# Two masked graph-attention layers with residuals and normalisation over 32 graphs

A Trainium2 kernel in raw Bass, and a series of changes to it. Each change is traced through the code, then its result is given.

The kernel runs 32 graphs through an eight-head attention layer and then a four-head one, numbering the work 0 to 63 and handling it in software-pipelined iterations, partly peeled and partly in two `Fori` loops with two iterations per trip. PE makes projections, scores, transposes and products; ACT and DVE split the transposes and the query, key and value projections into an fp16 high and low part; Pool builds masks, norm scalars and biases; SP issues all copies. Projection chunks follow the `plan` tables: each gets running counts that set its `work_ps` bank and the values that `work_done`, `work_hi_done` and `work_read` must reach. The split queries and keys land in `qk_hi` and `qk_lo`, and SP's `stack` copies them into `qk_stack` and `k_swap`, with `stacked` telling PE and ACT when the copies are complete. LAYER0 results stay in `mid`, the second layer's input.

## The inputs

The reference program's inputs, by name, type and shape:

~~~text
x: float32 [32, 256, 256]
adj: bool [32, 256, 256]
L0_gnn_gamma: float32 [256]
L0_gnn_beta: float32 [256]
L0_gnn_w_qkv: float32 [1536, 256]
L0_gnn_w_out: float32 [256, 512]
L0_gnn_b_out: float32 [256]
L1_gnn_Wq: float32 [256, 256]
L1_gnn_Wk: float32 [256, 256]
L1_gnn_Wv: float32 [256, 256]
L1_gnn_Wo: float32 [256, 256]
L1_gnn_bo: float32 [256]
~~~

## The kernel

This version passes the check below.

~~~python
from contextlib import ExitStack
import concourse.bass as bass
from concourse import mybir
F32 = mybir.dt.float32
F16 = mybir.dt.float16
U8 = mybir.dt.uint8
ALU = mybir.AluOpType
ACT = mybir.ActivationFunctionType
P = 128
GRAPHS, NODES, EMB = 32, 256, 256
HD = 64
NT = NODES // P
ET = EMB // P
VW = HD + 1
SCALE = HD ** -0.5
BIG = 3.0e38
WSCALE = 64.0
EPS = 1e-5
DMA = 16
INPUT_T, QK, V, ATTN_T, OUT = "input_t", "qk", "v", "attn_t", "out"
ALL = 2 * GRAPHS
FIRST_J, LAST_J = -3, ALL + 1
PEEL = 4
class Layer:
    def __init__(self, index, heads, heads_before, plan):
        self.index, self.heads, self.pairs, self.inner, self.plan = index, heads, heads // 2, heads * HD, plan
        self.first = index * GRAPHS
        self.head_base = heads_before - self.first * heads
LAYER0 = Layer(0, 8, 0,
               [(0, QK, 0, 1), (1, QK, 1, 1), (2, QK, 2, 1), (3, QK, 3, 1), (3, ATTN_T, 0, -1),
                (4, V, 0, 1), (4, ATTN_T, 1, -1), (5, INPUT_T, 0, 2), (6, OUT, 0, -1), (7, V, 1, 1)])
LAYER1 = Layer(1, 4, 8 * GRAPHS,
               [(0, QK, 0, 2), (1, V, 0, 1), (1, INPUT_T, 0, 3), (2, ATTN_T, 0, -1), (2, QK, 1, 2),
                (3, OUT, 0, -1)])
LAYERS = (LAYER0, LAYER1)
TRANSITION = {GRAPHS - 1: [(0, QK, 0, 1), (1, QK, 1, 1), (2, INPUT_T, 0, 2), (3, ATTN_T, 0, -1),
                           (3, ATTN_T, 1, -1), (4, V, 0, 1), (5, OUT, 0, -1), (6, QK, 0, 2), (7, QK, 1, 2),
                           (7, INPUT_T, 0, 3)],
              GRAPHS: [(0, QK, 0, 2), (1, V, 0, 1), (1, INPUT_T, 0, 3), (2, ATTN_T, 0, -1), (2, ATTN_T, 1, -1),
                       (2, QK, 1, 2), (3, OUT, 0, -1)]}
class Iteration:
    def __init__(self, i, u, layer=None):
        self.i, self.u, self.j = i, u, 2 * i + u
        self.fixed = isinstance(self.j, int)
        self.layer = layer or LAYERS[self.j >= GRAPHS]
    def plan(self):
        return TRANSITION.get(self.j, self.layer.plan) if self.fixed else self.layer.plan
    def before(self):
        return iteration_of(self.j - 1) if self.fixed else Iteration(self.i, self.u - 1, self.layer)
def iteration_of(j):
    return Iteration(j // 2, j % 2)
class Graph:
    def __init__(self, it, t):
        self.it, self.t = it, t
        t += it.u
        self.n, self.turn, self.par = 2 * it.i + t, it.i + t // 2, t % 2
        self.live = not it.fixed or 0 <= self.n < ALL
        self.layer = LAYERS[self.n >= GRAPHS] if it.fixed else it.layer
        self.index = self.n - self.layer.first
    def head(self, h):
        return self.n * self.layer.heads + self.layer.head_base + h
    def pair(self, p):
        return self.n * self.layer.pairs + self.layer.head_base // 2 + p
    def after(self, t):
        return Graph(self.it, self.t + t)
    def is_number(self, n):
        return self.it.fixed and self.n == n
def chunk_order():
    order = [(kind, index, it.j + shift) for it in map(iteration_of, range(FIRST_J, LAST_J + 1))
             for _, kind, index, shift in it.plan() if 0 <= it.j + shift < ALL]
    split = [key for key in order if key[0] != OUT]
    return {key: n for n, key in enumerate(order)}, {key: n for n, key in enumerate(split)}
PLACE, SPLIT_PLACE = chunk_order()
def place(kind, index, graph, places=PLACE):
    if graph.it.fixed:
        return places.get((kind, index, graph.n), -1)
    ly, steady = graph.layer, graph.layer.first + 8
    each = places[kind, index, steady + 1] - places[kind, index, steady]
    return each * (graph.n - steady) + places[kind, index, steady]
def through(kind, index, graph):
    return place(kind, index, graph) + 1
class Chunk:
    def __init__(self, it, step, kind, index, shift):
        self.step, self.kind, self.index, self.graph = step, kind, index, Graph(it, shift)
        self.count = place(kind, index, self.graph)
        self.split = place(kind, index, self.graph, SPLIT_PLACE) if kind != OUT else None
        known = self.graph.n if it.fixed else it.layer.first + 8
        self.bank = PLACE.get((kind, index, known), 0) % 2
def chunks(it, step):
    found = [Chunk(it, *entry) for entry in it.plan() if entry[0] == step]
    return [c for c in found if c.graph.live]
def chunks_before(it, step):
    return chunks(it, step - 1) if step else chunks(it.before(), it.before().layer.heads - 1)
def due(count):
    return not isinstance(count, int) or count > 0
def over_graphs(eng, iteration):
    for j in range(FIRST_J, PEEL):
        iteration(iteration_of(j))
    for layer in LAYERS:
        last = layer.first + GRAPHS
        with eng.Fori((layer.first + PEEL) // 2, (last - PEEL) // 2) as i:
            iteration(Iteration(i, 0, layer))
            iteration(Iteration(i, 1, layer))
        for j in range(last - PEEL, min(last + PEEL - 1, LAST_J) + 1):
            iteration(iteration_of(j))
def build(nc, x, adj, gamma, beta, wqkv0, wo0, bo0, wq1, wk1, wv1, wo1, bo1, out):
    with ExitStack() as ctx:
        def sb(name, shape, dtype=F32):
            return ctx.enter_context(nc.sbuf_tensor(name, shape, dtype))
        def psum(name):
            return ctx.enter_context(nc.psum_tensor(name, [P, 512], F32))
        def sem(name):
            return ctx.enter_context(nc.semaphore(name))
        score_ps = [psum(f"score_ps{b}") for b in range(2)]
        probT_ps = [psum(f"probT_ps{b}") for b in range(2)]
        value_ps = [psum(f"value_ps{b}") for b in range(2)]
        work_ps = [psum(f"work_ps{b}") for b in range(2)]
        ident = sb("ident", [P, P])
        eps_t = sb("eps_t", [P, NT])
        minus_half = sb("minus_half", [P, NT])
        minus_one = sb("minus_one", [P, NT])
        gamma_b = sb("gamma_b", [P, EMB])
        beta_b = sb("beta_b", [P, EMB])
        mid = sb("mid", [P, GRAPHS, NT, EMB])
        x_in = [sb(f"x_in{b}", [P, NT, EMB]) for b in range(2)]
        x_res = [sb(f"x_res{b}", [P, NT, EMB]) for b in range(2)]
        adj_in = [sb(f"adj_in{b}", [P, NT, NODES], U8) for b in range(2)]
        mask = [sb(f"mask{b}", [P, NT, NODES]) for b in range(2)]
        normed = sb("normed", [P, NT, EMB])
        scaled = sb("scaled", [P, NT, EMB])
        h_in = [sb(f"h_in{b}", [P, NT, EMB]) for b in range(2)]
        hT_hi = [sb(f"hT_hi{b}", [P, ET, NODES], F16) for b in range(2)]
        hT_lo = [sb(f"hT_lo{b}", [P, ET, NODES], F16) for b in range(2)]
        qk_hi = sb("qk_hi", [P, 4, 2 * NODES], F16)
        qk_lo = sb("qk_lo", [P, 4, 2 * NODES], F16)
        qk_stack = [sb(f"qk_stack{b}", [P, 2, 4, 2 * NODES], F16) for b in range(2)]
        k_swap = [sb(f"k_swap{b}", [P, 2, 4, NODES], F16) for b in range(2)]
        v_hi = [sb(f"v_hi{b}", [P, NT, 8, VW], F16) for b in range(2)]
        v_lo = [sb(f"v_lo{b}", [P, NT, 8, HD], F16) for b in range(2)]
        low_max = sb("low_max", [P, 2, NT])
        prob = [sb(f"prob{b}", [P, NT, NODES]) for b in range(2)]
        probT_hi = [sb(f"probT_hi{b}", [P, NT, NODES], F16) for b in range(2)]
        probT_lo = [sb(f"probT_lo{b}", [P, NT, NODES], F16) for b in range(2)]
        inv_sum = sb("inv_sum", [P, 2, NT, 2])
        attn = [sb(f"attn{b}", [P, NT, 8 * HD]) for b in range(2)]
        attnT_hi = sb("attnT_hi", [P, NT, 4, P], F16)
        attnT_lo = sb("attnT_lo", [P, NT, 4, P], F16)
        y = [sb(f"y{b}", [P, NT, EMB]) for b in range(2)]
        y_out = [sb(f"y_out{b}", [P, NT, EMB]) for b in range(2)]
        class Stats:
            def __init__(self, name):
                self.parts = sb(f"{name}_parts", [P, NT, 6])
                self.mv = sb(f"{name}_mv", [P, NT, 2])
                self.vpe = sb(f"{name}_vpe", [P, NT])
                self.rstd = sb(f"{name}_rstd", [P, NT])
                self.mr = sb(f"{name}_mr", [P, NT])
                self.nmr = sb(f"{name}_nmr", [P, NT])
        class Norm:
            def __init__(self, name, stats):
                self.stats = stats
                self.bn_done = sem(f"{name}_bn_done")
                self.mv_done = sem(f"{name}_mv_done")
                self.vpe_done = sem(f"{name}_vpe_done")
                self.rstd_done = sem(f"{name}_rstd_done")
                self.mr_done = sem(f"{name}_mr_done")
                self.nmr_done = sem(f"{name}_nmr_done")
        class Weights:
            def __init__(self, ly):
                self.w_hi = sb(f"w_hi{ly.index}", [P, ET, 3 * ly.inner], F16)
                self.w_lo = sb(f"w_lo{ly.index}", [P, ET, 3 * ly.inner], F16)
                self.wo_hi = sb(f"wo_hi{ly.index}", [P, ly.pairs, EMB], F16)
                self.wo_lo = sb(f"wo_lo{ly.index}", [P, ly.pairs, EMB], F16)
                self.bias = sb(f"bias{ly.index}", [P, EMB])
        x_loaded = [sem(f"x_loaded{b}") for b in range(2)]
        adj_loaded = [sem(f"adj_loaded{b}") for b in range(2)]
        res_loaded = [sem(f"res_loaded{b}") for b in range(2)]
        stored = [sem(f"stored{b}") for b in range(2)]
        stacked = [[sem(f"stacked{b}_{half}") for half in range(2)] for b in range(2)]
        x_norm = Norm("x", Stats("x_stats"))
        y_norm = Norm("y", Stats("y_stats"))
        x_normed, x_scaled, h_ready = sem("x_normed"), sem("x_scaled"), sem("h_ready")
        res_ready = sem("res_ready")
        mask_raw = sem("mask_raw")
        mask_ready = sem("mask_ready")
        finished = sem("finished")
        work_done, work_hi_done, work_read = sem("work_done"), sem("work_hi_done"), sem("work_read")
        scores_done, masked, probs = sem("scores_done"), sem("masked"), sem("probs")
        probT_done, probT_hi_done, probT_lo_done = sem("probT_done"), sem("probT_hi_done"), sem("probT_lo_done")
        values_done = sem("values_done")
        inv_done, attn_done = sem("inv_done"), sem("attn_done")
        qk_weights_loaded, v_weights_loaded = sem("qk_weights_loaded"), sem("v_weights_loaded")
        out_weights_loaded, weights1_loaded = sem("out_weights_loaded"), sem("weights1_loaded")
        affine_loaded, biases_loaded = sem("affine_loaded"), sem("biases_loaded")
        weights_hi, weights_lo = sem("weights_hi"), sem("weights_lo")
        zeroed, constants = sem("zeroed"), sem("constants")
        sp_passed, pool_passed, dve_passed = sem("sp_passed"), sem("pool_passed"), sem("dve_passed")
        weights = [Weights(ly) for ly in LAYERS]
        w0, w1 = weights
        stage0 = mid[:, 20:26].rearrange("p g t e -> p (g t e)").rearrange("p (c n) -> p c n", c=ET)
        stage_o0 = mid[:, 26:28].rearrange("p g t e -> p (g t) e")
        stage1 = mid[:, 28:31].rearrange("p g t e -> p (g t e)").rearrange("p (c n) -> p c n", c=ET)
        stage_o1 = mid[:, 31:32].rearrange("p g t e -> p (g t) e")
        def of_role(array, ly, k):
            return array[:, :, 0:2 * ly.inner].rearrange("p c (r k n) -> p c r k n", k=2, n=P)[:, :, :, k, :]
        def of_pair(array, p):
            return array[:, :, 2 * P * p:2 * P * (p + 1)]
        def of_values(array, ly):
            return array[:, :, 2 * ly.inner:]
        pieces = [(qk_weights_loaded, 2 * ET * DMA, of_pair(stage0, p), of_pair(w0.w_hi, p), of_pair(w0.w_lo, p))
                  for p in range(LAYER0.pairs)]
        pieces += [(v_weights_loaded, DMA, of_values(stage0, LAYER0), of_values(w0.w_hi, LAYER0),
                    of_values(w0.w_lo, LAYER0)),
                   (out_weights_loaded, DMA, stage_o0, w0.wo_hi[:, :, :], w0.wo_lo[:, :, :]),
                   (weights1_loaded, (2 * ET + 2) * DMA, stage1, w1.w_hi[:, :, :], w1.w_lo[:, :, :]),
                   (weights1_loaded, (2 * ET + 2) * DMA, stage_o1, w1.wo_hi[:, :, :], w1.wo_lo[:, :, :])]
        V_PIECE, OUT_PIECE = LAYER0.pairs, LAYER0.pairs + 1
        split_after = {(-2, 4): pieces[:V_PIECE], (-2, 7): pieces[V_PIECE:OUT_PIECE + 1],
                       (-1, 7): pieces[OUT_PIECE + 1:]}
        def pieces_after(it, step):
            return split_after.get((it.j, step), []) if it.fixed else []
        def normed_inputs(it):
            shifts = {-2: [2, 3], -1: []}.get(it.j, [2]) if it.fixed else [2]
            found = [(Graph(it, t), n == 1) for n, t in enumerate(shifts)]
            return [(g, second) for g, second in found if g.live and g.layer is LAYER0]
        def nodes_of(array, g):
            return array[bass.ds(g.index, 1)].rearrange("g (t p) c -> p (g t) c", p=P)
        def mid_of(g):
            return mid[:, bass.ds(g.index, 1)].rearrange("p g t e -> p (g t) e")
        def in_two(ps):
            return ps[:, :].rearrange("p (c n) -> p c n", c=2)
        def in_four(ps):
            return ps[:, :].rearrange("p (r n) -> p r n", n=P)
        def by_head(ps):
            return ps[:, :].rearrange("p (h d) -> p h d", d=HD)
        def qk_place(g, pair):
            return pair + (LAYER1.pairs * g.par if g.layer is LAYER1 else 0)
        def v_dest(tile, c):
            flat = tile[:, :, :, :].rearrange("p t h d -> p (t h) d")
            return flat[:, 8 * c:8 * c + 8, 0:HD]
        def v_head(ly, tile, kt, head, width):
            flat = tile[:, :, :, :].rearrange("p t h d -> p (t h) d")
            return flat[:, kt * ly.heads + head, 0:width]
        def attnT_dest(tile, c):
            flat = tile[:, :, :, :].rearrange("p t r n -> p (t r) n")
            return flat[:, 4 * c:4 * c + 4, :]
        def attnT_block(ly, tile, t, pair):
            flat = tile[:, :, :, :].rearrange("p t r n -> p (t r) n")
            return flat[:, t * ly.pairs + pair, :]
        FINISH_STEP, INPUT_NORM_STEP = 2, 3
        block = ctx.enter_context(nc.Block())
        @block.sync
        def _(sp):
            by_row = "(c p) n -> p c n"
            def load_input(g):
                if g.after(-2).layer is LAYER0:
                    if due(g.n - 1):
                        sp.wait_ge(x_normed, g.n - 1)
                else:
                    sp.wait_ge(work_done, through(INPUT_T, 0, g.after(-2)))
                if g.layer is LAYER0:
                    src = nodes_of(x, g)
                else:
                    if g.it.fixed and g.index < GRAPHS:
                        sp.wait_ge(stored[g.par], DMA * (g.index // 2 + 1))
                    src = mid_of(g)
                sp.dma_start(x_in[g.par][:, :, :], src).then_inc(x_loaded[g.par], DMA)
            def stack(g):
                sp.wait_ge(work_read, through(QK, g.layer.pairs - 1, g))
                sp.sem_inc(sp_passed, 1)
                if due(g.after(-1).head(0)):
                    sp.wait_ge(scores_done, g.after(-1).head(0))
                    sp.sem_inc(sp_passed, 1)
                for half in range(2):
                    rows, to = slice(HD * half, HD * half + HD), slice(0, g.layer.pairs)
                    at = slice(qk_place(g, 0), qk_place(g, g.layer.pairs))
                    both, swap = qk_stack[g.par][:, half, to, :], k_swap[g.par][:, half, to, :]
                    for dst, src in ((both[0:HD], qk_hi[rows, at, :]),
                                     (both[HD:P], qk_lo[rows, at, :]),
                                     (swap[0:HD], qk_lo[rows, at, NODES:2 * NODES]),
                                     (swap[HD:P], qk_hi[rows, at, NODES:2 * NODES])):
                        sp.dma_start(dst, src).then_inc(stacked[g.par][half], DMA)
            def iteration(it):
                if it.fixed:
                    shifts = [] if it.j < -1 else [3] if it.j < GRAPHS - 1 else [3, 4] if it.j < GRAPHS else [4]
                else:
                    shifts = [3 + it.layer.index]
                for t in shifts:
                    if Graph(it, t).live:
                        load_input(Graph(it, t))
                g = Graph(it, 2)
                if g.live:
                    if due(g.n - 1):
                        sp.wait_ge(mask_raw if g.after(-2).layer is LAYER0 else mask_ready, g.n - 1)
                        sp.sem_inc(sp_passed, 1)
                    sp.dma_start(adj_in[g.par][:, :, :], nodes_of(adj, g)).then_inc(adj_loaded[g.par], DMA)
                g = Graph(it, 0)
                if g.live:
                    if due(g.n - 1):
                        sp.wait_ge(work_read, through(OUT, 0, g.after(-2)))
                    src = nodes_of(x, g) if g.layer is LAYER0 else mid_of(g)
                    sp.dma_start(x_res[g.par][:, :, :], src).then_inc(res_loaded[g.par], DMA)
                projected = [Graph(it, t) for _, kind, index, t in it.plan()
                             if kind == QK and index == Graph(it, t).layer.pairs - 1 and Graph(it, t).live]
                for g in projected[:1]:
                    stack(g)
                g = Graph(it, -2)
                if g.live:
                    if g.is_number(0):
                        sp.wait_ge(weights_lo, len(pieces))
                    sp.wait_ge(finished, g.n + 1)
                    dst = mid_of(g) if g.layer is LAYER0 else nodes_of(out, g)
                    sp.dma_start(dst, y_out[g.par][:, :, :]).then_inc(stored[g.par], DMA)
                for g in projected[1:]:
                    stack(g)
                if it.fixed and it.j == GRAPHS + PEEL - 1:
                    for b in range(2):
                        sp.wait_ge(stored[b], DMA * GRAPHS // 2)
            load_input(Graph(iteration_of(0), 0))
            for k in range(2):
                rows = wqkv0[:, k * LAYER0.inner:(k + 1) * LAYER0.inner]
                for e in range(ET):
                    sp.dma_start(of_role(stage0, LAYER0, k)[:, e],
                                 rows[e * P:(e + 1) * P].rearrange("p (r n) -> p r n", n=P)).then_inc(
                                     qk_weights_loaded, DMA)
            for tile, row in ((gamma_b, gamma), (beta_b, beta)):
                sp.dma_start(tile[:, :], row.partition_broadcast(P)).then_inc(affine_loaded, DMA)
            load_input(Graph(iteration_of(0), 1))
            sp.dma_start(of_values(stage0, LAYER0), wqkv0[:, 2 * LAYER0.inner:].rearrange(by_row, p=P)).then_inc(
                v_weights_loaded, DMA)
            sp.dma_start(stage_o0, wo0.rearrange(by_row, p=P)).then_inc(out_weights_loaded, DMA)
            for tile, row in ((w0.bias, bo0), (w1.bias, bo1)):
                sp.dma_start(tile[:, :], row.partition_broadcast(P)).then_inc(biases_loaded, DMA)
            for k, w in enumerate((wq1, wk1)):
                for e in range(ET):
                    sp.dma_start(of_role(stage1, LAYER1, k)[:, e],
                                 w[e * P:(e + 1) * P].rearrange("p (r n) -> p r n", n=P)).then_inc(weights1_loaded, DMA)
            sp.dma_start(of_values(stage1, LAYER1), wv1.rearrange(by_row, p=P)).then_inc(weights1_loaded, DMA)
            sp.dma_start(stage_o1, wo1.rearrange(by_row, p=P)).then_inc(weights1_loaded, DMA)
            over_graphs(sp, iteration)
            for b in range(2):
                sp.wait_ge(stored[b], DMA * GRAPHS)
        @block.gpsimd
        def _(pool):
            nc.gpsimd.memset(ident[:, :], 0.0).then_inc(zeroed, 1)
            pool.wait_ge(zeroed, 1)
            nc.gpsimd.affine_select(out=ident[:, :], in_=ident[:, :], compare_op=ALU.not_equal, fill=1.0, base=0,
                                    pattern=[[-1, P]], channel_multiplier=1).then_inc(constants, 1)
            nc.gpsimd.memset(eps_t[:, :], EPS).then_inc(constants, 1)
            nc.gpsimd.memset(minus_half[:, :], -0.5).then_inc(constants, 1)
            nc.gpsimd.memset(minus_one[:, :], -1.0).then_inc(constants, 1)
            for b in range(2):
                nc.gpsimd.memset(v_hi[b][:, :, :, HD:VW], 1.0).then_inc(constants, 1)
            pool.wait_ge(constants, 6)
            def normaliser(norm, count):
                st = norm.stats
                nc.gpsimd.tensor_tensor(st.vpe[:, :], st.mv[:, :, 1], eps_t[:, :], ALU.add).then_inc(norm.vpe_done, 1)
                pool.wait_ge(norm.vpe_done, count)
                nc.gpsimd.tensor_tensor(st.rstd[:, :], st.vpe[:, :], minus_half[:, :],
                                        ALU.pow).then_inc(norm.rstd_done, 1)
                pool.wait_ge(norm.rstd_done, count)
                nc.gpsimd.tensor_tensor(st.mr[:, :], st.mv[:, :, 0], st.rstd[:, :],
                                        ALU.mult).then_inc(norm.mr_done, 1)
                pool.wait_ge(norm.mr_done, count)
                nc.gpsimd.tensor_tensor(st.nmr[:, :], st.mr[:, :], minus_one[:, :],
                                        ALU.mult).then_inc(norm.nmr_done, 1)
            def wide(row):
                return row[:, :].unsqueeze(1).broadcast_to([P, NT, EMB])
            def iteration(it):
                g = Graph(it, 1)
                if g.live:
                    pool.wait_ge(adj_loaded[g.par], DMA * (g.turn + 1))
                    if due(g.after(-1).head(0)):
                        pool.wait_ge(masked, g.after(-1).head(0))
                    pool.sem_inc(pool_passed, 1)
                    nc.gpsimd.tensor_scalar(mask[g.par][:, :, :], adj_in[g.par][:, :, :], BIG, BIG,
                                            ALU.mult, ALU.subtract).then_inc(
                                                mask_raw if g.layer is LAYER0 else mask_ready, 1)
                    if g.layer is LAYER0:
                        pool.wait_ge(mask_raw, g.n + 1)
                        pool.sem_inc(pool_passed, 1)
                        nc.gpsimd.affine_select(out=mask[g.par][:, :, :], in_=mask[g.par][:, :, :],
                                                compare_op=ALU.not_equal, fill=0.0, base=0,
                                                pattern=[[P, NT], [-1, NODES]],
                                                channel_multiplier=1).then_inc(mask_ready, 1)
                g = Graph(it, -2)
                if g.live:
                    pool.wait_ge(y_norm.mv_done, g.n + 1)
                    if due(g.n):
                        pool.wait_ge(finished, g.n)
                    normaliser(y_norm, g.n + 1)
                g = Graph(it, 0)
                if g.live:
                    if g.is_number(0):
                        pool.wait_ge(biases_loaded, 2 * DMA)
                    pool.wait_ge(res_loaded[g.par], DMA * (g.turn + 1))
                    nc.gpsimd.tensor_tensor(x_res[g.par][:, :, :], x_res[g.par][:, :, :],
                                            wide(weights[g.layer.index].bias), ALU.add).then_inc(res_ready, 1)
                for g, _ in normed_inputs(it):
                    pool.wait_ge(x_norm.mv_done, g.n + 1)
                    if due(g.n):
                        pool.wait_ge(x_normed, g.n)
                    normaliser(x_norm, g.n + 1)
                    if g.is_number(0):
                        pool.wait_ge(affine_loaded, 2 * DMA)
                    pool.wait_ge(x_normed, g.n + 1)
                    nc.gpsimd.tensor_tensor(scaled[:, :, :], normed[:, :, :], wide(gamma_b),
                                            ALU.mult).then_inc(x_scaled, 1)
                    pool.wait_ge(x_scaled, g.n + 1)
                    if due(g.n - 1):
                        pool.wait_ge(work_done, through(INPUT_T, 0, g.after(-2)))
                    nc.gpsimd.tensor_tensor(h_in[g.par][:, :, :], scaled[:, :, :], wide(beta_b),
                                            ALU.add).then_inc(h_ready, 1)
            over_graphs(pool, iteration)
        @block.scalar
        def _(act):
            def high_part(c):
                g, ps = c.graph, work_ps[c.bank]
                act.wait_ge(work_done, c.count + 1)
                if c.kind == INPUT_T:
                    e = nc.scalar.activation(hT_hi[g.par][:, :, :], in_two(ps), ACT.Copy)
                elif c.kind == QK:
                    old = g.after(-1 if g.layer is LAYER0 or g.is_number(GRAPHS) else -2)
                    if c.index == 0 and due(old.turn + 1):
                        for half in range(2):
                            act.wait_ge(stacked[old.par][half], 4 * DMA * (old.turn + 1))
                    e = nc.scalar.activation(qk_hi[:, qk_place(g, c.index), :], ps[:, :], ACT.Copy, scale=1 / WSCALE)
                elif c.kind == V:
                    if due(g.after(-1).head(0)):
                        act.wait_ge(values_done, g.after(-1).head(0))
                    e = nc.scalar.activation(v_dest(v_hi[g.par], c.index), by_head(ps), ACT.Copy,
                                             scale=1 / WSCALE)
                else:
                    e = nc.scalar.activation(attnT_dest(attnT_hi, c.index), in_four(ps), ACT.Copy)
                e.then_inc(work_hi_done, 1)
            def iteration(it):
                g, last, older = (Graph(it, t) for t in (0, -1, -2))
                for h in range(it.layer.heads):
                    b = h % 2
                    for c in chunks_before(it, h):
                        if c.kind != OUT:
                            high_part(c)
                    gt = g if h >= 1 else last
                    if gt.live:
                        n = g.head(h) - 1
                        act.wait_ge(probT_done, n + 1)
                        if due(n - 1):
                            act.wait_ge(values_done, n - 1)
                        nc.scalar.activation(probT_hi[1 - b][:, :, :], in_two(probT_ps[1 - b]),
                                             ACT.Copy).then_inc(probT_hi_done, 1)
                    if g.live:
                        n = g.head(h)
                        act.wait_ge(masked, n + 1)
                        if due(n - 1):
                            act.wait_ge(probT_done, n - 1)
                        for qt in range(NT):
                            e = nc.scalar.activation(prob[b][:, qt, :],
                                                     score_ps[b][:, qt * NODES:(qt + 1) * NODES],
                                                     ACT.Exp, bias=low_max[:, b, qt:qt + 1], scale=-1.0)
                        e.then_inc(probs, 1)
                    if h == FINISH_STEP and older.live:
                        act.wait_ge(y_norm.nmr_done, older.n + 1)
                        if due(older.turn):
                            act.wait_ge(stored[older.par], DMA * older.turn)
                        for t in range(NT):
                            e = nc.scalar.activation(y_out[older.par][:, t, :], y[older.par][:, t, :], ACT.Identity,
                                                     bias=y_norm.stats.nmr[:, t:t + 1], scale=y_norm.stats.rstd[:, t:t + 1])
                        e.then_inc(finished, 1)
                    for ahead, second in normed_inputs(it):
                        if h == (7 if second else INPUT_NORM_STEP):
                            act.wait_ge(x_norm.nmr_done, ahead.n + 1)
                            if due(ahead.n):
                                act.wait_ge(x_scaled, ahead.n)
                            for t in range(NT):
                                e = nc.scalar.activation(normed[:, t, :], x_in[ahead.par][:, t, :], ACT.Identity,
                                                         bias=x_norm.stats.nmr[:, t:t + 1],
                                                         scale=x_norm.stats.rstd[:, t:t + 1])
                            e.then_inc(x_normed, 1)
                    for loaded, count, stage, hi, _ in pieces_after(it, h):
                        act.wait_ge(loaded, count)
                        nc.scalar.activation(hi, stage, ACT.Copy, scale=WSCALE).then_inc(weights_hi, 1)
            over_graphs(act, iteration)
        @block.vector
        def _(dve):
            def partial_statistics(norm, tile):
                for t in range(NT):
                    e = nc.vector.bn_stats(norm.stats.parts[:, t, :], tile[:, t, :])
                e.then_inc(norm.bn_done, 1)
            def mean_and_variance(norm, count):
                st = norm.stats
                if due(count - 1):
                    dve.wait_ge(norm.nmr_done, count - 1)
                dve.wait_ge(norm.bn_done, count)
                dve.sem_inc(dve_passed, 1)
                for t in range(NT):
                    e = nc.vector.bn_aggr(st.mv[:, t, :], st.parts[:, t, :])
                e.then_inc(norm.mv_done, 1)
            def low_part(c):
                g, ps = c.graph, work_ps[c.bank]
                dve.wait_ge(work_hi_done, c.split + 1)
                if c.kind == INPUT_T:
                    e = nc.vector.tensor_tensor(hT_lo[g.par][:, :, :], in_two(ps), hT_hi[g.par][:, :, :], ALU.subtract)
                elif c.kind == QK:
                    at = qk_place(g, c.index)
                    e = nc.vector.scalar_tensor_tensor(out=qk_lo[:, at, :], in0=ps[:, :], scalar=1 / WSCALE,
                                                       in1=qk_hi[:, at, :], op0=ALU.mult, op1=ALU.subtract)
                elif c.kind == V:
                    flat = v_lo[g.par][:, :, :, :].rearrange("p t h d -> p (t h) d")
                    e = nc.vector.scalar_tensor_tensor(out=flat[:, 8 * c.index:8 * c.index + 8, :], in0=by_head(ps),
                                                       scalar=1 / WSCALE, in1=v_dest(v_hi[g.par], c.index),
                                                       op0=ALU.mult, op1=ALU.subtract)
                else:
                    e = nc.vector.tensor_tensor(attnT_dest(attnT_lo, c.index), in_four(ps),
                                                attnT_dest(attnT_hi, c.index), ALU.subtract)
                e.then_inc(work_read, 1)
            def residual(c):
                g = c.graph
                dve.wait_ge(work_done, c.count + 1)
                dve.wait_ge(res_ready, g.n + 1)
                if due(g.n - 1):
                    dve.wait_ge(finished, g.n - 1)
                nc.vector.scalar_tensor_tensor(out=y[g.par][:, :, :], in0=in_two(work_ps[c.bank]),
                                               scalar=1 / WSCALE, in1=x_res[g.par][:, :, :],
                                               op0=ALU.mult, op1=ALU.add).then_inc(work_read, 1)
                dve.wait_ge(work_read, c.count + 1)
                partial_statistics(y_norm, y[g.par])
            def iteration(it):
                g, nxt, last = (Graph(it, t) for t in (0, 1, -1))
                for h in range(it.layer.heads):
                    b = h % 2
                    before = chunks_before(it, h)
                    for c in before:
                        if c.kind == OUT:
                            residual(c)
                        else:
                            low_part(c)
                    gt = g if h >= 1 else last
                    if gt.live:
                        n = g.head(h) - 1
                        dve.wait_ge(probT_hi_done, n + 1)
                        nc.vector.tensor_tensor(probT_lo[1 - b][:, :, :], in_two(probT_ps[1 - b]),
                                                probT_hi[1 - b][:, :, :], ALU.subtract).then_inc(probT_lo_done, 1)
                    gv, pair = (g, (h - 2) // 2) if h >= 2 else (last, last.layer.pairs - 1)
                    pair_complete = h % 2 == 1 and gv.live
                    if pair_complete:
                        k = gv.pair(pair)
                        done = value_ps[pair % 2][:, 0:2 * NT * VW].rearrange("p (t h d) -> p t h d", t=NT, h=2)
                        dve.wait_ge(values_done, 2 * k + 2)
                        nc.vector.reciprocal(inv_sum[:, pair % 2], done[:, :, :, HD]).then_inc(inv_done, 1)
                    gs, hs = (g, h + 1) if h + 1 < it.layer.heads else (nxt, 0)
                    if gs.live:
                        if hs == 0:
                            dve.wait_ge(mask_ready, gs.n + 1)
                        dve.wait_ge(scores_done, g.head(h) + 2)
                        dve.sem_inc(dve_passed, 1)
                        for qt in range(NT):
                            sc = score_ps[1 - b][:, qt * NODES:(qt + 1) * NODES]
                            e = nc.vector.tensor_tensor_reduce(sc, sc, mask[gs.par][:, qt, :], -SCALE, BIG,
                                                               ALU.add, ALU.min, low_max[:, 1 - b, qt:qt + 1])
                        e.then_inc(masked, 1)
                    if pair_complete:
                        dve.wait_ge(inv_done, k + 1)
                        if due(gv.n - 1) and pair == 0:
                            old = gv.after(-2)
                            dve.wait_ge(work_done, through(ATTN_T, old.layer.pairs // 2 - 1, old))
                        dst = attn[gv.par][:, :, pair * P:(pair + 1) * P].rearrange("p t (h d) -> p t h d", h=2)
                        nc.vector.tensor_tensor(dst, done[:, :, :, 0:HD],
                                                inv_sum[:, pair % 2].unsqueeze(3).broadcast_to([P, NT, 2, HD]),
                                                ALU.mult).then_inc(attn_done, 1)
                    for c in before:
                        if c.kind == OUT:
                            mean_and_variance(y_norm, c.graph.n + 1)
                    for ahead, second in normed_inputs(it):
                        if h == (3 if second else 1):
                            if second:
                                dve.wait_ge(x_norm.mv_done, ahead.n)
                            dve.wait_ge(x_loaded[ahead.par], DMA * (ahead.turn + 1))
                            partial_statistics(x_norm, x_in[ahead.par])
                        if h == (3 if second else 2):
                            mean_and_variance(x_norm, ahead.n + 1)
                    for _, _, stage, hi, lo in pieces_after(it, h):
                        dve.wait_ge(weights_hi, [piece[2] is stage for piece in pieces].index(True) + 1)
                        nc.vector.scalar_tensor_tensor(out=lo, in0=stage, scalar=WSCALE, in1=hi,
                                                       op0=ALU.mult, op1=ALU.subtract).then_inc(weights_lo, 1)
            over_graphs(dve, iteration)
        @block.tensor
        def _(pe):
            def split_product(dst, terms):
                mms = [(a, b) for lhi, llo, rhi, rlo in terms for a, b in ((lhi, rhi), (lhi, rlo), (llo, rhi))]
                for n, (a, b) in enumerate(mms):
                    m = nc.tensor.matmul(dst, a, b, start=n == 0, stop=n == len(mms) - 1)
                return m
            def input_transposed(c):
                g, ps = c.graph, work_ps[c.bank]
                if g.layer is LAYER0:
                    src = h_in[g.par]
                    pe.wait_ge(h_ready, g.n + 1)
                else:
                    src = x_in[g.par]
                    pe.wait_ge(x_loaded[g.par], DMA * (g.turn + 1))
                for t in range(NT):
                    for e in range(ET):
                        at = e * NODES + t * P
                        m = nc.tensor.transpose(ps[:, at:at + P], src[:, t, e * P:(e + 1) * P], ident[:, :])
                return m
            def queries_keys(c):
                w = weights[c.graph.layer.index]
                for k in range(2):
                    at = (2 * c.index + k) * P
                    m = split_product(work_ps[c.bank][:, k * NODES:(k + 1) * NODES],
                                      [(w.w_hi[:, e, at:at + P], w.w_lo[:, e, at:at + P],
                                        hT_hi[c.graph.par][:, e, :], hT_lo[c.graph.par][:, e, :]) for e in range(ET)])
                return m
            def values_projected(c):
                ly, w = c.graph.layer, weights[c.graph.layer.index]
                tiles = [c.index] if ly is LAYER0 else range(NT)
                for k, t in enumerate(tiles):
                    m = split_product(work_ps[c.bank][:, k * ly.inner:(k + 1) * ly.inner],
                                      [(hT_hi[c.graph.par][:, e, t * P:(t + 1) * P], hT_lo[c.graph.par][:, e, t * P:(t + 1) * P],
                                        w.w_hi[:, e, 2 * ly.inner:], w.w_lo[:, e, 2 * ly.inner:])
                                       for e in range(ET)])
                return m
            def attention_transposed(c):
                ly = c.graph.layer
                if c.index == 0:
                    pe.wait_ge(attn_done, c.graph.pair(ly.pairs))
                for k in range(4):
                    t, pair = divmod(4 * c.index + k, ly.pairs)
                    m = nc.tensor.transpose(work_ps[c.bank][:, k * P:(k + 1) * P],
                                            attn[c.graph.par][:, t, pair * P:(pair + 1) * P], ident[:, :])
                return m
            def output_product(c):
                ly, w = c.graph.layer, weights[c.graph.layer.index]
                for t in range(NT):
                    m = split_product(work_ps[c.bank][:, t * EMB:(t + 1) * EMB],
                                      [(attnT_block(ly, attnT_hi, t, p), attnT_block(ly, attnT_lo, t, p),
                                        w.wo_hi[:, p, :], w.wo_lo[:, p, :]) for p in range(ly.pairs)])
                return m
            def work(c):
                if due(c.count - 1):
                    pe.wait_ge(work_read, c.count - 1)
                if c.graph.is_number(0) and c.kind in (QK, V, OUT):
                    pe.wait_ge(weights_lo, {QK: c.index, V: V_PIECE, OUT: OUT_PIECE}[c.kind] + 1)
                if c.graph.is_number(GRAPHS) and c.kind == QK:
                    pe.wait_ge(weights_lo, len(pieces))
                if c.kind == INPUT_T:
                    m = input_transposed(c)
                elif c.kind == QK:
                    if c.index == 0:
                        pe.wait_ge(work_read, through(INPUT_T, 0, c.graph))
                    m = queries_keys(c)
                elif c.kind == V:
                    m = values_projected(c)
                elif c.kind == ATTN_T:
                    m = attention_transposed(c)
                else:
                    pe.wait_ge(work_read, through(ATTN_T, c.graph.layer.pairs // 2 - 1, c.graph))
                    m = output_product(c)
                m.then_inc(work_done, 1)
            def scores(g, h):
                n = g.head(h)
                if h < 2:
                    pe.wait_ge(stacked[g.par][h], 4 * DMA * (g.turn + 1))
                if due(n - 1):
                    pe.wait_ge(probs, n - 1)
                for qt in range(NT):
                    dst = score_ps[h % 2][:, qt * NODES:(qt + 1) * NODES]
                    stack, swap = qk_stack[g.par][:, h % 2, h // 2, :], k_swap[g.par][:, h % 2, h // 2, :]
                    q = stack[:, qt * P:(qt + 1) * P]
                    nc.tensor.matmul(dst, q, stack[:, NODES:], start=True, stop=False)
                    m = nc.tensor.matmul(dst, q, swap, start=False, stop=True)
                m.then_inc(scores_done, 1)
            def transpose_probs(g, h):
                n, b = g.head(h), h % 2
                pe.wait_ge(probs, n + 1)
                if due(n - 1):
                    pe.wait_ge(probT_lo_done, n - 1)
                for qt in range(NT):
                    for kt in range(NT):
                        at = kt * NODES + qt * P
                        m = nc.tensor.transpose(probT_ps[b][:, at:at + P], prob[b][:, qt, kt * P:(kt + 1) * P],
                                                ident[:, :])
                m.then_inc(probT_done, 1)
            def values(g, h):
                ly, n, b, pair = g.layer, g.head(h), h % 2, h // 2
                pe.wait_ge(probT_lo_done, n + 1)
                if h % 2 == 0:
                    k = g.pair(pair)
                    if due(k - 1):
                        pe.wait_ge(attn_done, k - 1)
                for qt in range(NT):
                    at = (qt * 2 + h % 2) * VW
                    dst = value_ps[pair % 2][:, at:at + VW]
                    for kt in range(NT):
                        p_hi = probT_hi[b][:, kt, qt * P:(qt + 1) * P]
                        p_lo = probT_lo[b][:, kt, qt * P:(qt + 1) * P]
                        nc.tensor.matmul(dst, p_hi, v_head(ly, v_hi[g.par], kt, h, VW), start=kt == 0, stop=False)
                        nc.tensor.matmul(dst[:, 0:HD], p_hi, v_head(ly, v_lo[g.par], kt, h, HD),
                                         start=False, stop=False)
                        m = nc.tensor.matmul(dst, p_lo, v_head(ly, v_hi[g.par], kt, h, VW),
                                             start=False, stop=kt == NT - 1)
                m.then_inc(values_done, 1)
            def iteration(it):
                g, nxt, last = (Graph(it, t) for t in (0, 1, -1))
                for h in range(it.layer.heads):
                    gt, ht = (g, h - 1) if h >= 1 else (last, last.layer.heads - 1)
                    if gt.live:
                        transpose_probs(gt, ht)
                    gs, hs = (g, h + 1) if h + 1 < it.layer.heads else (nxt, 0)
                    if gs.live:
                        scores(gs, hs)
                    gv, hv = (g, h - 2) if h >= 2 else (last, last.layer.heads - 2 + h)
                    if gv.live:
                        values(gv, hv)
                    for c in chunks(it, h):
                        work(c)
            pe.wait_ge(constants, 6)
            over_graphs(pe, iteration)
def kernel(x, adj, L0_gnn_gamma, L0_gnn_beta, L0_gnn_w_qkv, L0_gnn_w_out, L0_gnn_b_out,
           L1_gnn_Wq, L1_gnn_Wk, L1_gnn_Wv, L1_gnn_Wo, L1_gnn_bo):
    import numpy as np
    import concourse.bacc as bacc
    from concourse.bass_utils import run_bass_kernel_spmd
    given = [("x", x), ("adj", adj), ("gamma", L0_gnn_gamma), ("beta", L0_gnn_beta),
             ("wqkv0", np.asarray(L0_gnn_w_qkv).T), ("wo0", np.asarray(L0_gnn_w_out).T), ("bo0", L0_gnn_b_out),
             ("wq1", L1_gnn_Wq), ("wk1", L1_gnn_Wk), ("wv1", L1_gnn_Wv), ("wo1", L1_gnn_Wo), ("bo1", L1_gnn_bo)]
    nc = bacc.Bacc("TRN2", target_bir_lowering=False, num_devices=1)
    arrays, args = {}, []
    for name, a in given:
        a = np.ascontiguousarray(a)
        arrays[f"in_{name}"] = a
        args.append(nc.dram_tensor(f"in_{name}", a.shape, mybir.dt.from_np(a.dtype), kind="ExternalInput").ap())
    out = nc.dram_tensor("out", (GRAPHS, NODES, EMB), F32, kind="ExternalOutput").ap()
    build(nc, *args, out)
    got = run_bass_kernel_spmd(nc, [arrays], core_ids=[0])
    return got.results[0]["out"]
~~~

## The check

Each version is built for the chip and then run in the instruction-level simulator with its race detector on. The run must end, and the outputs must be finite and agree with the reference within bounds. A version can fail by a data race (a PSUM bank conflict among them), a semaphore race, a deadlock, NaN or inf, wrong values, a read of memory that it has not written, or a refusal by the build. The simulator fills memory that was never written with NaN and refuses most reads of bytes that still belong to an earlier tile.

## Change 1, to the kernel above

~~~diff
--- before.py
+++ after.py
@@ -17,7 +17,7 @@
 WSCALE = 64.0
 EPS = 1e-5
 DMA = 16
-INPUT_T, QK, V, ATTN_T, OUT = "input_t", "qk", "v", "attn_t", "out"
+INPUT_T, QK, V, ATTN_T, OUT_BEGIN, OUT = "input_t", "qk", "v", "attn_t", "out_begin", "out"
 ALL = 2 * GRAPHS
 FIRST_J, LAST_J = -3, ALL + 1
 PEEL = 4
@@ -28,7 +28,8 @@
         self.head_base = heads_before - self.first * heads
 LAYER0 = Layer(0, 8, 0,
                [(0, QK, 0, 1), (1, QK, 1, 1), (2, QK, 2, 1), (3, QK, 3, 1), (3, ATTN_T, 0, -1),
-                (4, V, 0, 1), (4, ATTN_T, 1, -1), (5, INPUT_T, 0, 2), (6, OUT, 0, -1), (7, V, 1, 1)])
+                (4, V, 0, 1), (4, ATTN_T, 1, -1), (5, INPUT_T, 0, 2), (5, OUT_BEGIN, 0, -1),
+                (6, OUT, 0, -1), (7, V, 1, 1)])
 LAYER1 = Layer(1, 4, 8 * GRAPHS,
                [(0, QK, 0, 2), (1, V, 0, 1), (1, INPUT_T, 0, 3), (2, ATTN_T, 0, -1), (2, QK, 1, 2),
                 (3, OUT, 0, -1)])
~~~

The change defines a chunk kind `OUT_BEGIN` and enters it in LAYER0's plan at step 5, which makes eleven entries per graph, and leaves `TRANSITION` as it was. Two things are to be checked: whether `c.bank` alternates between the `work_ps` buffers in step with `c.count` inside the `Fori` loops, and whether `work`, `high_part` and `low_part` do for `OUT_BEGIN` what an output product needs.

In the loops `self.bank` is taken from `known = it.layer.first + 8` for every trip, while `place` advances `c.count` by `each`, now 11 per LAYER0 graph. V 1 of one iteration and QK 0 of the next have consecutive counts, yet their steady places lie 10 apart, so both get the same bank. QK 0's waits on `work_read` reach no further than `c.count - 1`, which leaves V 1 unread. That is a fault, but this loop starts at iteration 4.

Peeled iteration 1 comes sooner. There graph 0 has ATTN_T at counts 19 and 21, OUT_BEGIN at 23 and OUT at 24. `work` sends OUT_BEGIN to its final `else`, an output product. ACT's test `c.kind != OUT` then hands it to `high_part`, whose final `else` copies the product over `attnT_hi` blocks 0 to 3 once `work_done` is 24.

PE's OUT waits for `work_read` at 23 and, for ATTN_T, at 22. Chunk 23 is released only by the 24th increment. OUT's matmuls therefore read `attnT_hi` unordered against that ACT write: a data race.

Verdict: it fails with a data race.

Result: the version failed with a data race.

~~~text
RaceCondition: Single-core race (core 0)
READ(attnT_hi) without proper synchronization with prior op WRITE(attnT_hi) which is Activation instruction #81, but this READ is only synchronized with Activation instructions through #80.
Prior Instruction I-1402 : ACT Activation wait:S[work_done]>=24 out=[dt.float16@attnT_hi_set:[[1024, 128], [1, 512]]] in=[dt.float32@work_ps1_set:[[512, 128], [1, 512]], 0, 1, 0] func=ActivationFunctionType.Copy  update:S[work_hi_done]++1
Current Instruction I-5359 :  PE Matmult wait:S[work_read]>=22 out=[dt.float32@work_ps0_set:[[512, 128], [1, 256]]] in=[dt.float16@wo_hi0_set:[[1024, 128], [1, 256]], dt.float16@attnT_hi_set:[[1024, 128], [1, 128]]] start_tensor_calc=True stop_tensor_calc=False tile_size=(128, 128) tile_position=(0, 0) 
~~~

## Change 2, to the kernel above

~~~diff
--- before.py
+++ after.py
@@ -175,7 +175,7 @@
         adj_loaded = [sem(f"adj_loaded{b}") for b in range(2)]
         res_loaded = [sem(f"res_loaded{b}") for b in range(2)]
         stored = [sem(f"stored{b}") for b in range(2)]
-        stacked = [[sem(f"stacked{b}_{half}") for half in range(2)] for b in range(2)]
+        stacked = [sem(f"stacked{half}") for half in range(2)]
         x_norm = Norm("x", Stats("x_stats"))
         y_norm = Norm("y", Stats("y_stats"))
         x_normed, x_scaled, h_ready = sem("x_normed"), sem("x_scaled"), sem("h_ready")
@@ -232,8 +232,6 @@
             return ps[:, :].rearrange("p (r n) -> p r n", n=P)
         def by_head(ps):
             return ps[:, :].rearrange("p (h d) -> p h d", d=HD)
-        def qk_place(g, pair):
-            return pair + (LAYER1.pairs * g.par if g.layer is LAYER1 else 0)
         def v_dest(tile, c):
             flat = tile[:, :, :, :].rearrange("p t h d -> p (t h) d")
             return flat[:, 8 * c:8 * c + 8, 0:HD]
@@ -271,14 +269,13 @@
                     sp.wait_ge(scores_done, g.after(-1).head(0))
                     sp.sem_inc(sp_passed, 1)
                 for half in range(2):
-                    rows, to = slice(HD * half, HD * half + HD), slice(0, g.layer.pairs)
-                    at = slice(qk_place(g, 0), qk_place(g, g.layer.pairs))
-                    both, swap = qk_stack[g.par][:, half, to, :], k_swap[g.par][:, half, to, :]
-                    for dst, src in ((both[0:HD], qk_hi[rows, at, :]),
-                                     (both[HD:P], qk_lo[rows, at, :]),
-                                     (swap[0:HD], qk_lo[rows, at, NODES:2 * NODES]),
-                                     (swap[HD:P], qk_hi[rows, at, NODES:2 * NODES])):
-                        sp.dma_start(dst, src).then_inc(stacked[g.par][half], DMA)
+                    rows, all_pairs = slice(HD * half, HD * half + HD), slice(0, g.layer.pairs)
+                    both, swap = qk_stack[g.par][:, half, all_pairs, :], k_swap[g.par][:, half, all_pairs, :]
+                    for dst, src in ((both[0:HD], qk_hi[rows, all_pairs, :]),
+                                     (both[HD:P], qk_lo[rows, all_pairs, :]),
+                                     (swap[0:HD], qk_lo[rows, all_pairs, NODES:2 * NODES]),
+                                     (swap[HD:P], qk_hi[rows, all_pairs, NODES:2 * NODES])):
+                        sp.dma_start(dst, src).then_inc(stacked[half], DMA)
             def iteration(it):
                 if it.fixed:
                     shifts = [] if it.j < -1 else [3] if it.j < GRAPHS - 1 else [3, 4] if it.j < GRAPHS else [4]
@@ -419,11 +416,10 @@
                 if c.kind == INPUT_T:
                     e = nc.scalar.activation(hT_hi[g.par][:, :, :], in_two(ps), ACT.Copy)
                 elif c.kind == QK:
-                    old = g.after(-1 if g.layer is LAYER0 or g.is_number(GRAPHS) else -2)
-                    if c.index == 0 and due(old.turn + 1):
+                    if c.index == 0 and due(g.n):
                         for half in range(2):
-                            act.wait_ge(stacked[old.par][half], 4 * DMA * (old.turn + 1))
-                    e = nc.scalar.activation(qk_hi[:, qk_place(g, c.index), :], ps[:, :], ACT.Copy, scale=1 / WSCALE)
+                            act.wait_ge(stacked[half], 4 * DMA * g.n)
+                    e = nc.scalar.activation(qk_hi[:, c.index, :], ps[:, :], ACT.Copy, scale=1 / WSCALE)
                 elif c.kind == V:
                     if due(g.after(-1).head(0)):
                         act.wait_ge(values_done, g.after(-1).head(0))
@@ -500,9 +496,8 @@
                 if c.kind == INPUT_T:
                     e = nc.vector.tensor_tensor(hT_lo[g.par][:, :, :], in_two(ps), hT_hi[g.par][:, :, :], ALU.subtract)
                 elif c.kind == QK:
-                    at = qk_place(g, c.index)
-                    e = nc.vector.scalar_tensor_tensor(out=qk_lo[:, at, :], in0=ps[:, :], scalar=1 / WSCALE,
-                                                       in1=qk_hi[:, at, :], op0=ALU.mult, op1=ALU.subtract)
+                    e = nc.vector.scalar_tensor_tensor(out=qk_lo[:, c.index, :], in0=ps[:, :], scalar=1 / WSCALE,
+                                                       in1=qk_hi[:, c.index, :], op0=ALU.mult, op1=ALU.subtract)
                 elif c.kind == V:
                     flat = v_lo[g.par][:, :, :, :].rearrange("p t h d -> p (t h) d")
                     e = nc.vector.scalar_tensor_tensor(out=flat[:, 8 * c.index:8 * c.index + 8, :], in0=by_head(ps),
@@ -659,7 +654,7 @@
             def scores(g, h):
                 n = g.head(h)
                 if h < 2:
-                    pe.wait_ge(stacked[g.par][h], 4 * DMA * (g.turn + 1))
+                    pe.wait_ge(stacked[h], 4 * DMA * (g.n + 1))
                 if due(n - 1):
                     pe.wait_ge(probs, n - 1)
                 for qt in range(NT):
~~~

The change keeps one `stacked` semaphore per half instead of one per parity and half, and drops `qk_place`, so both layers index `qk_hi` and `qk_lo` by pair alone. Two things are to be checked: whether one graph's copies have all landed before the next graph's can raise `stacked[half]`, and whether `high_part`'s wait protects `qk_hi` and `qk_lo` from overwriting while `stack` still reads them.

`stack` issues four copies per half, so `stacked[half]` gains 4 × 16 = 64 per graph, in LAYER1 too. QK 0 of graph n waits in `high_part` for both halves at `4 * DMA * g.n`, that is 64n. `low_part` waits for that chunk's `work_hi_done`, and `stack` waits for `work_read` at `through(QK, g.layer.pairs - 1, g)`. Graph n's copies are thus issued after 64n is reached, and until then graphs 0 to n - 1 are the only contributors, with exactly 64n between them. All of them have landed, so the wait in `scores` for 64(n + 1) is met only by graph n's complete copies.

Every graph uses slots from 0 up, and the readers to protect are graph n - 1's eight copies. ACT writes slot 0 after 64n on both semaphores, when those eight are finished. Chunks with index 1 to 3 follow on ACT's queue, a strict FIFO by the Trainium skill's page "PSUM — Partial Sum Buffer". DVE writes `qk_lo` after the same chunk's `work_hi_done`. Each overwrite follows the reads.

Verdict: it passes the check.

Result: the version passed the check.

## Change 3, on top of change 2

~~~diff
--- before.py
+++ after.py
@@ -598,9 +598,9 @@
                         m = nc.tensor.transpose(ps[:, at:at + P], src[:, t, e * P:(e + 1) * P], ident[:, :])
                 return m
             def queries_keys(c):
-                w = weights[c.graph.layer.index]
+                ly, w = c.graph.layer, weights[c.graph.layer.index]
                 for k in range(2):
-                    at = (2 * c.index + k) * P
+                    at = k * ly.inner + c.index * P
                     m = split_product(work_ps[c.bank][:, k * NODES:(k + 1) * NODES],
                                       [(w.w_hi[:, e, at:at + P], w.w_lo[:, e, at:at + P],
                                         hT_hi[c.graph.par][:, e, :], hT_lo[c.graph.par][:, e, :]) for e in range(ET)])
~~~

The change makes `queries_keys` take its weight columns at `k * ly.inner + c.index * P` instead of `(2 * c.index + k) * P`. Two things are to be checked: whether the pieces that graph 0's wait on `weights_lo` covers include every column the chunk reads, and whether `w_hi` and `w_lo` hold role `k` of pair `c.index` at that offset, given the order in which `of_role` fills the staging.

Graph 0's QK chunk waits for `weights_lo` at `c.index + 1`, and piece p holds columns 256p to 256p + 255. Chunk 0 now reads columns 0 to 127 and, for `k` = 1, 512 to 639, which belong to piece 2. With `c.index == 0` PE also waits for `work_read` at `through(INPUT_T, 0, c.graph)`, which is 1. DVE splits all four QK pieces at step 4 of iteration -2 and makes that increment at step 6. VectorE's queue is a strict FIFO by the Trainium skill's page "PSUM — Partial Sum Buffer", so every column read is filled.

`of_role` views the columns as `(r k n)` with `k=2, n=P`, so role k of pair r is 128-column block 2r + k, and the split pieces keep those columns. In LAYER0 the new offset is block 4k + r. Chunk 0 takes blocks 0 and 4, the queries of pairs 0 and 2; chunk 1 takes 1 and 5, the keys of those pairs. In LAYER1 chunk 0 takes blocks 0 and 2, both queries. `scores` multiplies queries by queries and keys by keys, so the values are finite and wrong.

Verdict: it gives wrong values.

Result: the version gave wrong values.

~~~text
output 0 (32, 256, 256): relative error 5.649e-01 (under 2e-2 is asked for); farthest at (22, 45, 139): -1.7380247116088867 for 1.7014504671096802
~~~
